# A change to a kernel

A Trainium2 kernel in raw Bass. Each change is traced through the code before it is run; then its result is given, and at the end why.

## The reference

~~~python
import numpy as np
import jax
import jax.numpy as jnp
def _softmax(x, axis=-1):
    return jax.nn.softmax(x, axis=axis)
def _gelu(x):
    return jax.nn.gelu(x, approximate=True)
def _silu(x):
    return jax.nn.silu(x)
def _sigmoid(x):
    return jax.nn.sigmoid(x)
def _layernorm(x, axis=-1, eps=1e-05):
    m = jnp.mean(x, axis=axis, keepdims=True)
    v = jnp.var(x, axis=axis, keepdims=True)
    return (x - m) / jnp.sqrt(v + eps)
def _scatter_add(tgt, idx, src, axis=0):
    return tgt.at[idx].add(src)
def _segment_sum(src, seg, n):
    return jax.ops.segment_sum(src, seg, n)
kernel_name = 'mk_recurrent_d1_jaxref_r8_d2db1f'
def setup_inputs(seed: int=0):
    np.random.seed(seed)
    _w = jnp.asarray
    def _L0_attn_setup():
        import jax, jax.numpy as jnp
        import numpy as np
        import math
        HIDDEN = 512
        NUM_HEADS = 32
        HEAD_DIM = HIDDEN // NUM_HEADS
        SCALE = 1.0 / HEAD_DIM
        def _alibi_slopes(n_heads: int) -> np.ndarray:
            cp2 = 2 ** math.floor(math.log2(n_heads))
            base = 2 ** (-2 ** (-(math.log2(cp2) - 3)))
            slopes = base ** np.arange(1, cp2 + 1, dtype=np.float32)
            if cp2 != n_heads:
                extra_base = 2 ** (-2 ** (-(math.log2(2 * cp2) - 3)))
                n_rem = min(cp2, n_heads - cp2)
                extra = extra_base ** np.arange(1, 1 + 2 * n_rem, 2, dtype=np.float32)
                slopes = np.concatenate([slopes, extra])
            return slopes.astype(np.float32)
        key = jax.random.key(seed)
        k1, k2, k3, k4, k5 = jax.random.split(key, 5)
        B, S = (2, 256)
        return {'hidden_states': jax.random.normal(k1, (B, S, HIDDEN), dtype=jnp.float32), 'w_attn': jax.random.normal(k2, (HIDDEN, 3 * HIDDEN), dtype=jnp.float32) * 0.02, 'b_attn': jnp.zeros((3 * HIDDEN,), dtype=jnp.float32), 'w_proj': jax.random.normal(k3, (HIDDEN, HIDDEN), dtype=jnp.float32) * 0.02, 'b_proj': jnp.zeros((HIDDEN,), dtype=jnp.float32)}
    _L0_attn_in = _L0_attn_setup()
    def _L0_ffn_setup():
        import jax, jax.numpy as jnp
        import numpy as np
        B, T, D_IN, D_OUT = (8, 256, 512, 512)
        N_LORAS, RANK = (16, 32)
        SCALING = 1.0
        key = jax.random.key(seed)
        ks = jax.random.split(key, 8)
        std = 1.0 / D_IN ** 0.5
        x = jax.random.normal(ks[0], (B, T, D_IN), dtype=jnp.float32)
        idx = jax.random.randint(ks[1], (B,), 0, N_LORAS)
        gate = jax.nn.one_hot(idx, N_LORAS, dtype=jnp.float32)
        kernel = jax.random.normal(ks[2], (D_IN, D_OUT), dtype=jnp.float32) * std
        bias = jnp.zeros((D_OUT,), dtype=jnp.float32)
        lora_A = jax.random.normal(ks[3], (N_LORAS, RANK, D_IN), dtype=jnp.float32) * std
        lora_B = jax.random.normal(ks[4], (N_LORAS, D_OUT, RANK), dtype=jnp.float32) * 0.01
        lora_A_shared = jax.random.normal(ks[5], (RANK, D_IN), dtype=jnp.float32) * std
        lora_B_shared = jax.random.normal(ks[6], (D_OUT, RANK), dtype=jnp.float32) * 0.01
        return {'x': x, 'gate': gate, 'kernel': kernel, 'bias': bias, 'lora_A': lora_A, 'lora_B': lora_B, 'lora_A_shared': lora_A_shared, 'lora_B_shared': lora_B_shared}
    _L0_ffn_in = _L0_ffn_setup()
    _d = {'L0_attn_hidden_states': _L0_attn_in['hidden_states'], 'L0_attn_w_attn': _L0_attn_in['w_attn'], 'L0_attn_b_attn': _L0_attn_in['b_attn'], 'L0_attn_w_proj': _L0_attn_in['w_proj'], 'L0_attn_b_proj': _L0_attn_in['b_proj'], 'L0_ffn_gate': _L0_ffn_in['gate'], 'L0_ffn_kernel': _L0_ffn_in['kernel'], 'L0_ffn_bias': _L0_ffn_in['bias'], 'L0_ffn_lora_A': _L0_ffn_in['lora_A'], 'L0_ffn_lora_B': _L0_ffn_in['lora_B'], 'L0_ffn_lora_A_shared': _L0_ffn_in['lora_A_shared'], 'L0_ffn_lora_B_shared': _L0_ffn_in['lora_B_shared']}
    _x0 = _d['L0_attn_hidden_states']
    _d['L0_attn_hidden_states'] = jax.random.normal(jax.random.fold_in(jax.random.key(seed), 1), (2, 1024, 512), dtype=_x0.dtype)
    del _x0
    return _d
def reference(L0_attn_hidden_states, L0_attn_w_attn, L0_attn_b_attn, L0_attn_w_proj, L0_attn_b_proj, L0_ffn_gate, L0_ffn_kernel, L0_ffn_bias, L0_ffn_lora_A, L0_ffn_lora_B, L0_ffn_lora_A_shared, L0_ffn_lora_B_shared):
    def _L0_attn_ref(hidden_states, w_attn, b_attn, w_proj, b_proj):
        import jax, jax.numpy as jnp
        import numpy as np
        import math
        HIDDEN = 512
        NUM_HEADS = 32
        HEAD_DIM = HIDDEN // NUM_HEADS
        SCALE = 1.0 / HEAD_DIM
        def _alibi_slopes(n_heads: int) -> np.ndarray:
            cp2 = 2 ** math.floor(math.log2(n_heads))
            base = 2 ** (-2 ** (-(math.log2(cp2) - 3)))
            slopes = base ** np.arange(1, cp2 + 1, dtype=np.float32)
            if cp2 != n_heads:
                extra_base = 2 ** (-2 ** (-(math.log2(2 * cp2) - 3)))
                n_rem = min(cp2, n_heads - cp2)
                extra = extra_base ** np.arange(1, 1 + 2 * n_rem, 2, dtype=np.float32)
                slopes = np.concatenate([slopes, extra])
            return slopes.astype(np.float32)
        B, S, _ = hidden_states.shape
        H, D = (NUM_HEADS, HEAD_DIM)
        qkv = hidden_states @ w_attn + b_attn
        q, k, v = jnp.split(qkv, 3, axis=-1)
        q = q.reshape(B, S, H, D)
        k = k.reshape(B, S, H, D)
        v = v.reshape(B, S, H, D)
        scores = jnp.einsum('bqhd,bkhd->bhqk', q, k) * SCALE
        slopes = jnp.asarray(_alibi_slopes(H))
        pos = jnp.arange(S)
        rel = pos[None, :] - pos[:, None]
        bias = slopes[:, None, None] * rel[None, :, :]
        causal = rel <= 0
        scores = jnp.where(causal[None, None], scores + bias[None], -jnp.inf)
        attn = jax.nn.softmax(scores, axis=-1)
        out = jnp.einsum('bhqk,bkhd->bqhd', attn, v).reshape(B, S, HIDDEN)
        return out @ w_proj + b_proj
    def _L0_ffn_ref(x, gate, kernel, bias, lora_A, lora_B, lora_A_shared, lora_B_shared):
        import jax, jax.numpy as jnp
        import numpy as np
        B, T, D_IN, D_OUT = (8, 256, 512, 512)
        N_LORAS, RANK = (16, 32)
        SCALING = 1.0
        base_out = jnp.matmul(x, kernel) + bias
        b = gate.shape[0]
        x_flat = x.reshape(b, -1, x.shape[-1])
        A_eff = jnp.einsum('bn,nri->bri', gate, lora_A)
        B_eff = jnp.einsum('bn,nor->bor', gate, lora_B)
        Ax = jnp.einsum('bri,bti->btr', A_eff, x_flat)
        delta_flat = jnp.einsum('bor,btr->bto', B_eff, Ax)
        Ax_s = jnp.einsum('ri,bti->btr', lora_A_shared, x_flat)
        delta_flat = delta_flat + jnp.einsum('or,btr->bto', lora_B_shared, Ax_s)
        delta = delta_flat.reshape(x.shape[:-1] + (kernel.shape[-1],))
        return base_out + (SCALING * delta).astype(base_out.dtype)
    x = L0_attn_hidden_states
    xn = _layernorm(x, axis=-1)
    s = _L0_attn_ref(xn, L0_attn_w_attn, L0_attn_b_attn, L0_attn_w_proj, L0_attn_b_proj)
    g = _silu(_L0_ffn_ref(xn, L0_ffn_gate, L0_ffn_kernel, L0_ffn_bias, L0_ffn_lora_A, L0_ffn_lora_B, L0_ffn_lora_A_shared, L0_ffn_lora_B_shared))
    x = x + s * g
    return x
_drawn_inputs = setup_inputs
def setup_inputs(seed=0):
    import zlib
    import numpy as np
    out = dict(_drawn_inputs(seed))
    spreads = {'L0_attn_b_attn': (0.0, 0.304), 'L0_attn_b_proj': (0.0, 0.1), 'L0_ffn_bias': (0.0, 2.0)}
    factors = {'L0_ffn_gate': 8.0,
     'L0_ffn_lora_A': 8.0,
     'L0_ffn_lora_B': 8.0,
     'L0_ffn_lora_A_shared': 29.329,
     'L0_ffn_lora_B_shared': 29.511,
     'L0_ffn_kernel': 8.0}
    for name, (base, spread) in spreads.items():
        noise = np.random.default_rng([zlib.crc32(name.encode()), seed]).standard_normal(out[name].shape)
        drawn = base * np.exp(spread * noise) if base else spread * noise
        out[name] = jnp.asarray(drawn.astype(out[name].dtype))
    for name, factor in factors.items():
        out[name] = (out[name] * factor).astype(out[name].dtype)
    return out
~~~

## The kernel

This version passes the check below. Parts that the changes do not touch are left out, as marked.

~~~python
from contextlib import ExitStack
import concourse.bass as bass
from concourse import mybir
F32 = mybir.dt.float32
BF16 = mybir.dt.bfloat16
F16 = mybir.dt.float16
I32 = mybir.dt.int32
ALU = mybir.AluOpType
AX = mybir.AxisListType
ACT = mybir.ActivationFunctionType
P = 128
BATCH, SEQ, HID = 2, 1024, 512
TOK = BATCH * SEQ
HEADS = 32
# ... lines 15 to 17 left out
DT_HEADS = P // HD
DTS = HEADS // DT_HEADS
STEPS = 4
CH = 512
CHUNKS = SEQ // CH
QT = SEQ // P
CT = CH // P
PIECES = 3
HALF = 64
PAIRS = HG // 2
# ... lines 28 to 46 left out
W_SCALE = 2.0 ** 14
EXPONENT = 0x7F800000
SMALLEST = 1e-18
VC = 2 * HD
LORAS, RANK, GROUPS = 16, 32, 8
GTOK = TOK // GROUPS
NR = LORAS * RANK
RC = 2 * RANK
UNITS = [(c, kb) for c in range(CHUNKS) for kb in range(CT * (c + 1))]
NU = len(UNITS)
SLOTS = 8
ROW = [t % 2 * (QT // 2) + t // 2 for t in range(QT)]
def slots(t, at):
    return ROW[t] * SLOTS + at
FILLS = [(((4, 0, 4),), slots(4, 0)), (((0, 0, 1), (2, 0, 3)), slots(0, 7)), (((5, 0, 4),), slots(5, 2)),
         (((1, 0, 2), (3, 0, 2)), slots(1, 6)), (((6, 0, 4),), slots(6, 3)), (((4, 4, 1), (6, 4, 3)), slots(4, 7)),
         (((7, 0, 4),), slots(7, 0)), (((3, 2, 2), (5, 4, 2)), slots(3, 6)), (((7, 4, 4),), slots(7, 4))]
MAXES = [(2 * pair + half, f) for pair in range(PAIRS) for f in range(len(FILLS)) for half in range(2)]
NM = len(MAXES)
PER_UNIT = NM // NU
HALF_U, HALF_M = NU // 2, NM // 2
RING = 3
QUARTER = CH // 2
PER_FFN = 4
GATE_ORDER = [4 * i + t for i in range(TOK // P // 4) for t in (0, 2, 1, 3)]
FIRST_MAXES = [(0, i) for i in range(NM)] + [(1, i) for i in range(HALF_M)]
PARTS = [(dt, b, 0, CHUNKS, DT_HEADS) for dt in range(DTS) for b in range(BATCH)][:-1]\
    + [(DTS - 1, BATCH - 1, 1, 1, HG), (DTS - 1, BATCH - 1, 0, 1, DT_HEADS)]
LAST = len(PARTS) - 1
ROUND_ODD = LAST - 1
LINKS = 3
NT = TOK // P
QK_AT = (3, 7)
NEG_AT = -(-NM // PER_FFN)
INVERSE_AT, NORMAL_AT = (CT, 2), (7, 5)
LAST_AT = {ROUND_ODD: (1, 5), LAST: (6, 9)}
WP_AT = 12
AHEAD, BY_ACT, BUFFERS = 14, 9, 5
THIRDS = range(KT - 1)
def firsts(i):
    return [(i, k) for k in THIRDS]
PROJ_AT = {(1, 0): firsts(0), (1, 2): firsts(1), (1, 4): firsts(2), (1, 6): firsts(3),
           (2, 0): firsts(4), (2, 2): firsts(5), (2, 4): firsts(6), (2, 6): firsts(7), (2, 8): firsts(8),
           (2, 9): [(0, 3), (1, 3)], (2, 10): [(2, 3), (3, 3)], (2, 11): [(4, 3), (5, 3)], (3, 0): [(6, 3), (7, 3)]}
for n in range(1, 10, 2):
# ... lines 92 to 113 stand in the diff
    def __init__(self, trip, u):
        last = trip == DTS - 1
        after = STEPS - 1 - u if last else STEPS
        self.near, self.far = after >= 1, after >= 2
        self.qk = after >= 3
        self.v = after >= 2 and (trip or u)
        self.neg = after >= 1
class Tally:
    def __init__(self, n=0):
        self.n = n
    def add(self, k=1):
        self.n += k
        return self.n
def attention_and_gate(nc, x, w_qk, w_v, b_qk, b_v, w_proj, b_proj, gate, w_ffn, b_ffn, lora_a, lora_b,
                       lora_as, lora_bs, ident_d, ident16_d, identb_d, mask_d, maskb_d, alibi_d, pick_d, ones_d, out):
    ctx = ExitStack()
    with ctx:
        def sb(name, shape, dt):
            return ctx.enter_context(nc.sbuf_tensor(name, shape, dt))
        def sem(name):
            return ctx.enter_context(nc.semaphore(name))
        sums_d = nc.dram_tensor("sums_d", [HEADS, TOK], F32, kind="Internal").ap()
        inv_d = nc.dram_tensor("inv_d", [HEADS, TOK], F32, kind="Internal").ap()
        alibi16_d = nc.dram_tensor("alibi16_d", [HEADS // HG, 2, PIECES, PAIRS * SEQ], F16, kind="Internal").ap()
        g_d = nc.dram_tensor("g_d", [TOK, HID], F32, kind="Internal").ap()
        xs = sb("xs", [P, HALVES, KT, TOK], F16)
        att = sb("att", [P, KT, TOK], F32)
        qks = [sb(f"qks{i}", [P, 2, PAIRS, SEQ], F16) for i in range(STEPS)]
        sc = [sb(f"sc{i}", [P, 2 * PAIRS, SEQ], F16) for i in range(STEPS)]
        va = [sb(f"va{b}", [P, QT, DT_HEADS, VC], F32) for b in range(BATCH)]
        probs = [sb(f"probs{i}", [P, HG, CH], F32) for i in range(3)]
        wqk = [sb(f"wqk{g}", [P, KT, P], F32) for g in range(2)]
        wv = sb("wv", [P, KT, P], F32)
        wqks = [sb(f"wqks{g}", [P, HALVES, KT, P], F16) for g in range(2)]
        wvs = sb("wvs", [P, HALVES, KT, P], F16)
        largest = sb("largest", [P, 8], F32)
        onesf = sb("onesf", [8, P], F32)
        diag = sb("diag", [8, 8], F32)
        bound = sb("bound", [P, 6], F32)
        power = sb("power", [P, 6], F32)
        inverse_p = sb("inverse_p", [P, 6], F32)
        scale = sb("scale", [P, 6], F32)
        back = sb("back", [P, 6], F32)
# ... lines 157 to 161 left out
        bqk_all = sb("bqk_all", [2 * DTS, P], F32)
# ... lines 163 to 167 left out
        qk = sb("qk", [P, SEQ], F32)
# ... lines 169 to 186 left out
        inv_t = sb("inv_t", [P, 2, 64], F32)
# ... lines 188 to 285 left out
        def q_of(u, half, rows, pair, lo, hi):
            return qks[u][rows_of(half, rows), 0, pair, lo:hi]
        def k_of(u, half, rows, pair, lo, hi):
            return qks[u][rows_of(half, rows), 1, pair, lo:hi]
# ... lines 290 to 299 left out
        alibi_in = junk[:, :, :].rearrange("p a b -> p (a b)")[0:DTS * 2 * PIECES * HG, :]
# ... lines 301 to 339 left out
        def repeated(a, at, n):
            return bass.AP(tensor=a.tensor, offset=a.offset, ap=[*a.ap[:at], [0, n], *a.ap[at:]])
# ... lines 342 to 346 left out
        def _(sp):
# ... lines 348 to 363 left out
            sp.dma_start(watt[:, 0:4 * SEQ], w_qk.rearrange("g (k a) n -> (g k) (a n)", k=P // (2 * DTS))).then_inc(s_watt[0], 16)
# ... lines 365 to 414 left out
            def store_raw(trip, u, c):
# ... lines 416 to 419 left out
                at = b * SEQ + c * CH
                sp.dma_start(att[g * 64:(g + 1) * 64, bass.ds(dt, 1), at:at + CH],
                             raw[c][0:P:2, :]).then_inc(s_raw[c], 16)
                sp.dma_start(sums_d[bass.ds(dt * DT_HEADS + g * HG, HG), at:at + CH],
                             raw[c][1:P:VC, :]).then_inc(s_raw[c], 16)
            sp.wait_ge(s_unit, 1)
            for half in range(2):
                sp.dma_start(alibi16_d[:, half].rearrange("g a (h n) -> g a h n", h=PAIRS),
                             alibi_out[half:DTS * 2 * PIECES * HG:2, :]).then_inc(s_alibi, 16)
# ... lines 429 to 448 left out
            def stretches(t, p):
                dt, b, c, chunks, heads = PARTS[p]
                at = b * SEQ + c * CH
                return t[dt * DT_HEADS:dt * DT_HEADS + heads, at:at + chunks * CH]\
# ... lines 453 to 473 left out
            def outputs(lo, hi):
                for i in range(lo, hi):
                    pooled = sum(j <= i for j in END_POOL)
# ... lines 477 to 481 left out
            def early_loads(trip, u):
                if trip < DTS - 1 and u < 2:
                    load_wqk(u, trip + 1)
                if trip < DTS - 1 and u == 2:
                    sp.wait_ge(s_wlo, 4 + 3 * trip)
                    load_wv(trip + 1)
            def step(trip, u, last):
                plan = Plan(trip, u)
                p = part_before(trip, u)
                if plan.v:
# ... lines 492 to 494 left out
                if last and u == 2:
                    store_inverses(p)
                    inverses(p)
                if last and u == 3:
# ... lines 499 to 501 left out
                if trip == DTS - 2 and u == 3:
# ... lines 503 to 507 left out
                if last and u == 1:
                    load_four(xt, x, 1)
                store_raw(trip, u, 0)
                if p is not None and not (last and u == 2):
                    store_inverses(p)
                    inverses(p)
                if plan.neg:
                    neg_rows(trip, u + 1)
                if plan.qk:
# ... lines 517 to 520 left out
                if last and u == 2:
# ... lines 522 to 524 left out
                if last and u == 1:
                    sp.wait_ge(s_v, vs.n)
                    load_four(gt, g_d, 1)
                if last and u == 3:
# ... lines 529 to 535 left out
            for trip in range(DTS - 1):
                for u in range(STEPS):
                    step(trip, u, False)
            for u in range(STEPS):
                step(DTS - 1, u, True)
# ... lines 541 to 543 left out
        def _(pe):
# ... lines 545 to 611 left out
            def next_bank(banks, freed, tally, again=False):
                bank = turn.n % RING
                if users[bank]:
                    before, count = users[bank]
                    pe.wait_ge(before, count)
# ... lines 617 to 653 left out
            def max_pair(trip, ahead, i):
                u = ahead % STEPS
                h, f = MAXES[i]
                pair = h // 2
# ... lines 658 to 662 left out
                at = 0
                for t, first, segments in runs:
                    w = segments * P
                    own = first + segments - 1 == t
                    last = at + w == CH
                    for half in range(2):
                        m = pe.matmul(to[half][:, at:at + w], q_of(u, half, ROWS_MAX, pair, t * P, (t + 1) * P),
                                      k_of(u, half, ROWS_MAX, pair, first * P, first * P + w), start=True,
                                      stop=not own)
                        if last and not own:
                            m.then_inc(s_mx, 1)
                    at += w
                    if own:
                        for e in range(2):
                            lo = at - P + e * HALF
                            for half in range(2):
# ... lines 679 to 681 left out
                                if last and e == 1:
# ... lines 683 to 691 left out
            def score_part(trip, u, n, pair):
                c, kb = UNITS[n]
                w = width(n)
                if n == 0 and pair == 0:
# ... lines 696 to 698 left out
                for j in range(2):
                    m = pe.matmul(stp[pairs.n % 2][:, j, 0:w], k_of(u, j, ROWS_ALL, pair, kb * P, (kb + 1) * P),
                                  q_of(u, j, ROWS_ALL, pair, (c + 1) * CH - w, (c + 1) * CH), start=True,
# ... lines 702 to 711 left out
            def pv_part(trip, u, n):
                c, kb = UNITS[n]
                w = width(n)
                g, b = u % 2, u // 2
                exps.add(2)
                pe.wait_ge(s_exp, exps.n + 2)
                if kb == 0:
                    chunks.add()
                    pe.wait_ge(s_acc_free, chunks.n)
                for h in range(HG):
                    m = pe.matmul(accp[VC * h:VC * (h + 1), CH - w:CH], va[b][:, kb, g * HG + h, :],
                                  probs[(exps.n // 2 - 1) % 3][:, h, 0:w], start=(kb == 0),
                                  stop=(n == NU - 1 or UNITS[n + 1][0] != c))
                m.then_inc(s_pv, 1)
# ... lines 726 to 756 left out
                            m = pe.matmul(ring[i][j * RC:(j + 1) * RC, 0:GTOK], acat[:, aa, k, g, :],
                                          xs[:, xa, k, g * GTOK:(g + 1) * GTOK],
                                          start=(k == 0 and (aa, xa) == PASSES[0]),
                                          stop=(k == KT - 1 and (aa, xa) == PASSES[-1]))
                m.then_inc(s_ax, 1)
            pe.wait_ge(s_const, 16 * 4)
            splits.add()
            pe.wait_ge(s_wlo, splits.n)
            pe.wait_ge(s_bcat, 16 * (GROUPS + 2))
            todo = list(FIRST_MAXES)
            for i in range(NT):
                tile = GATE_ORDER[i]
                if i == 0:
                    pe.wait_ge(s_axe, 4)
                if i >= 4:
                    pe.wait_ge(s_z, i - 3)
                for k in range(KT):
                    for wa, xa in PASSES:
                        pe.matmul(ring[i % 4], xs[:, xa, k, tile * P:(tile + 1) * P], wfs[:, wa, k, :],
                                  start=(k == 0 and (wa, xa) == PASSES[0]), stop=False)
                    if todo and k % 2:
                        max_pair(0, *todo.pop(0))
                        todo.pop(0)
                if i % 2:
                    for n in (i - 1, i):
                        g, at = GATE_ORDER[n] // 2, GATE_ORDER[n] % 2 * P
                        rows = rows_of(g % 2, RC)
                        pe.matmul(ring[n % 4], axT[rows, g // 2 * GTOK + at:g // 2 * GTOK + at + P], bcat[rows, g // 2, :],
                                  start=False, stop=True).then_inc(s_ff, 1)
                if i in QK_AT:
                    qk_all(2, QK_AT.index(i))
                if i == NEG_AT + 1:
                    neg_part(0)
                if i == NT - 2:
                    assert not todo
                    at_all.append(next_bank(scale_banks, s_bound, Tally()))
                    in_row(1, 2)
            on_all(1, 2)
            assert not todo
            pe.sem_inc(s_pv, 3)
            pe.wait_ge(s_z, NT - 2)
            score_part(0, 0, 0, 0)
            for t in range(CT):
                v_part(0, 1, 0, t, CT)
# ... lines 801 to 807 stand in the diff
                if what == "v" and plan.v and part < 2:
                    v_part(trip, (u // 2 + 1) % 2, 4 * (u % 2) + 2 * at[0], part, 2)
                if what == "neg" and plan.neg and part == 2:
                    neg_part(trip, not plan.far)
            def projected(i, k):
                to = (ahead_banks if i < AHEAD and k < KT - 1 else last_banks)[i]
                b, c = i // QT, i % QT // CT
                at = i % CT * P
                first = KT - 1 if i < AHEAD and k == KT - 1 else 0
                last = KT - 2 if i < AHEAD and k < KT - 1 else KT - 1
                for wa, xa in PASSES:
                    m = pe.matmul(to[:, :], atp[:, k, b, c, xa, at:at + P], wpp[wa][:, k, :],
                                  start=(k == first and (wa, xa) == PASSES[0]),
                                  stop=(k == last and (wa, xa) == PASSES[-1]))
                if k == KT - 1:
                    m.then_inc(s_op, 1)
                elif k == last:
                    m.then_inc(s_ahead, 1)
            def split_parts(n):
                pe.wait_ge(s_athi, n)
                pe.wait_ge(s_atlo, n)
            def in_ring(i, k):
                if (i, k) == (0, 0):
                    pe.wait_ge(s_wpp, 1)
                    split_parts(2 * (DTS - 1) - 1)
                if (i, k) == (QT, 0):
                    split_parts(2 * (DTS - 1))
                if (i, k) == (0, KT - 1):
                    split_parts(2 * (DTS - 1) + 1)
                if k == 0 and i < BY_ACT:
                    ahead_banks[i] = next_bank([], s_part_act, Tally(i))
                elif k == 0:
                    ahead_banks[i] = next_bank([], s_part_dve, Tally(i - BY_ACT))
                elif k == KT - 1:
                    last_banks[i] = next_bank([], s_y, Tally(i))
                projected(i, k)
# ... lines 844 to 872 stand in the diff
                    step(trip, u, False)
            for u in range(STEPS):
                step(DTS - 1, u, True)
            def all_of(*parts):
                for i, k in parts:
                    projected(i, k)
            split_parts(2 * DTS)
            for i in (8, 9):
                in_ring(i, KT - 1)
            pe.wait_ge(s_acc_free, chunks.n + 1)
            for t in range(CT):
                m = pe.matmul(accp[:, t * HG:(t + 1) * HG], raw[CHUNKS - 1][:, t * P:(t + 1) * P], ident[:, 1:P:VC],
                              start=True, stop=True)
            m.then_inc(s_sel, 1)
            in_ring(10, KT - 1)
            pe.wait_ge(s_exp, 2 + pairs.n)
            for i, bank in zip((11, 14, 15, 12), ring):
                last_banks[i] = bank
            all_of((11, KT - 1))
            pe.wait_ge(s_selinv, 2)
            for t in range(CT):
                m = pe.matmul(accp[HALF:P, t * P:(t + 1) * P], inv_rows[:, t, :], ident[:, :], start=True, stop=True)
            m.then_inc(s_spread, 1)
            all_of(*firsts(14), *firsts(15))
            pe.wait_ge(s_endhi, 1)
            pe.wait_ge(s_endlo, 1)
            all_of((12, KT - 1))
            in_ring(13, KT - 1)
            all_of((14, KT - 1), (15, KT - 1))
        @block.scalar
        def _(act):
            def roots(i):
                act.wait_ge(s_var, i + 1)
                act.activation(std[:, :], meanvar[:, :, 1], ACT.Sqrt, scale=1 / X_SCALE ** 2).then_inc(s_std, 1)
            def first_pieces(i):
                for t in range(4):
                    act.wait_ge(s_xn, 4 * i + t + 1)
                    act.activation(xp[i][:, 0, t, :], xin[i][:, t, :], ACT.Copy).then_inc(s_xhi, 1)
            scalings = Tally()
            def weights_out(trip, pieces_t, whole, weight_scale, s, count):
                flat = whole[:, :, :].rearrange("p k n -> p (k n)")
                act.wait_ge(s, count)
                act.activation(flat, flat, ACT.Identity, scale=weight_scale).then_inc(s_wscaled, 1)
# ... lines 916 to 934 left out
            def qk_out(trip, ahead, lo, n):
# ... lines 936 to 939 left out
                act.activation(qk[:, lo:lo + n], bank[:, 0:n], ACT.Identity, bias=bqk[g][:, 0:1], scale=qk_back[:, 0:1])\
# ... lines 941 to 962 left out
                act.wait_ge(s_bscaled, bscales.n)
            def wv_out(trip):
                vloads.add(16)
                weights_out(trip, wvs, wv, scale[:, 1:2], s_wv, vloads.n)
            roots(0)
            first_pieces(0)
            roots(1)
            transposed(0)
            first_pieces(1)
            transposed(1)
            act.wait_ge(s_scale, 1)
            wqk_out(0, 0)
            wv_out(0)
            roots(2)
            wqk_out(0, 1)
            first_pieces(2)
            qk_out(0, 0, 0, CH)
            roots(3)
            transposed(2)
            qk_out(0, 0, CH, CH)
            first_pieces(3)
            v_out(0, 0, 0, 4)
            transposed(3)
            v_out(0, 0, 4, 4)
            act.wait_ge(s_scale, 2)
            weights_out(0, wfs, wf, scale[:, 2:3], s_wf, 48)
            for c in range(CHUNKS):
                qk_out(0, 1, c * CH, CH)
            for i in range(4):
                act.wait_ge(s_ax, i + 1)
                act.activation(axT[:, i * GTOK:(i + 1) * GTOK], ring[i][:, 0:GTOK], ACT.Identity,
                               scale=ratio[:, :]).then_inc(s_axe, 1)
            act.sem_inc(s_exp, 2)
            for i in range(NT):
                if i + 1 in QK_AT:
                    qk_out(0, 2, QK_AT.index(i + 1) * CH, CH)
                if i == NEG_AT:
                    neg_out(0)
                act.wait_ge(s_z, i + 1)
                if i == 8:
                    act.wait_ge(s_gst[0], 16 * 8)
                act.activation(g_t[i % 8], z_t[i % 2][:, :], ACT.Silu).then_inc(s_g, 1)
                act.wait_ge(s_g, i + 1)
# ... lines 1006 to 1012 stand in the diff
                    neg_out(trip)
                if what == "v" and plan.v:
                    v_out(trip, (u // 2 + 1) % 2, 4 * (u % 2) + 2 * at[0], 2)
            def part_out(i):
                act.wait_ge(s_ahead, i + 1)
                if i >= BUFFERS:
                    act.wait_ge(s_added, i + 1 - BUFFERS)
                act.activation(ahead_t[i % BUFFERS], ahead_banks[i][:, :], ACT.Identity, scale=back_proj[:, 0:1])\
                   .then_inc(s_part_act, 1)
            def step(trip, u, last):
                plan = Plan(trip, u)
                for n in range(NU):
                    w = width(n)
                    buf = probs[used.n % 3]
                    act.wait_ge(s_pv, used.n + 1)
                    for pair in range(2):
                        i = pairs.n
                        pairs.add()
# ... lines 1031 to 1039 stand in the diff
                        if pair == 0 and last and n:
                            for i, k in PROJ_AT.get((u, n - 1), ()):
                                if i < BY_ACT and k == KT - 2:
                                    part_out(i)
                    used.add()
                    if trip == u == n == 0:
                        v_out(0, 1, 0, CT)
                    if u == 0 and n < 2:
                        act.wait_ge(s_gst[1 + n], 16 * 4)
            for trip in range(DTS - 1):
                for u in range(STEPS):
                    step(trip, u, False)
            for u in range(STEPS):
                step(DTS - 1, u, True)
            act.wait_ge(s_am, LAST + 2)
            t, hi, lo, bias = pieces_at(ROUND_ODD)
            act.activation(hi, t, ACT.Identity, bias=bias).then_inc(s_endhi, 1)
        @block.vector
        def _(dve):
            larges = Tally()
            def link_large():
                larges.add()
                dve.wait_ge(s_large, larges.n)
            def largest_to(col, t, parts=P):
                dve.tensor_reduce(largest[0:parts, col:col + 1], t, AX.X, ALU.max, apply_absolute_value=True)\
                   .then_inc(s_large, 1)
                link_large()
            def over_all(n, i):
                dve.sem_inc(s_col, 1)
                over_row(n, i)
                dve.wait_ge(s_row, 2 * i + 2)
            def over_row(n, i):
                dve.wait_ge(s_row, 2 * i + 1)
                dve.tensor_reduce(largest[0:n, 7:8], at_all[i][0:n, 0:P], AX.X, ALU.max).then_inc(s_large, 1)
                link_large()
                dve.tensor_scalar(diag[0:n, 0:n], ident[0:n, 0:n], largest[0:n, 7:8], None, ALU.mult).then_inc(s_col, 1)
            def qk_units():
                dve.tensor_scalar(qk_scale[:, :], scale[:, 0:1], QK_TOP / W_SCALE, QK_CAP, ALU.mult, ALU.min)\
                   .then_inc(s_large, 1)
                dve.tensor_scalar(qk_unit[:, :], power[:, 0:1], 1 / QK_TOP, 1 / QK_CAP, ALU.mult, ALU.max)\
                   .then_inc(s_large, 1)
                larges.add()
                link_large()
                dve.tensor_scalar(alibi_unit[:, :], qk_scale[:, :], qk_scale[:, 0:1], None, ALU.mult).then_inc(s_large, 1)
# ... lines 1084 to 1087 left out
                dve.tensor_scalar(alibi_out, alibi_in, alibi_unit[0:DTS * 2 * PIECES * HG, 0:1], None, ALU.mult)\
                   .then_inc(s_unit, 1)
            def scales(lo, hi, then=None):
# ... lines 1091 to 1103 left out
                last = dve.tensor_scalar(scale[:, lo:hi], r, W_SCALE, None, ALU.mult)
                if then is None:
                    last.then_inc(s_scale, 1)
                else:
                    last.then_inc(s_large, 1)
                    link_large()
                    then()
            for i in range(4):
# ... lines 1112 to 1131 left out
                if i == 1:
# ... lines 1133 to 1136 left out
                    largest_to(2, bqk_all[:, :], 2 * DTS)
                    over_all(3, 0)
                    dve.tensor_reduce(bound[:, 1:2], at_all[0][:, P:P + 2], AX.X, ALU.max).then_inc(s_large, 1)
# ... lines 1140 to 1176 left out
            def pieces_of(to_hi, to_lo, what, hi_again):
                dve.tensor_scalar(to_hi, what, scale[:, 3:4], None, ALU.mult).then_inc(s_large, 1)
                link_large()
                return dve.scalar_tensor_tensor(out=to_lo, in0=what, scalar=scale[:, 3:4], in1=hi_again,
# ... lines 1181 to 1201 left out
            def max_part(trip, i):
# ... lines 1203 to 1206 left out
                at = (h % 2 * PAIRS + h // 2) * QT * SLOTS + FILLS[f][1]
                dve.tensor_reduce(tops[:, at:at + CT], bank[:, :].rearrange("p (s n) -> p s n", n=P), AX.X, ALU.max)\
                   .then_inc(s_mx_free, 1)
            def neg_part(trip, link):
                if link == 0:
# ... lines 1212 to 1216 left out
                    for r in range(2):
                        ins = dve.tensor_reduce(top[:, :].rearrange("p (h t r) -> p h t r", h=HG, r=2)[:, :, :, r],
                                                rows[:, :, r], AX.X, ALU.max)
                else:
                    dve.wait_ge(s_top, links.n)
                both = [t[:, :].rearrange("p (a b) -> p a b", a=2) for t in (top,)]\
                    + [negmax[:, :, a * PAIRS:(a + 1) * PAIRS, :].rearrange("p a b c -> p a (b c)") for a in range(HALVES)]
                if link == 1:
                    ins = dve.tensor_scalar(both[1], both[0], -1 / NEG_UNIT, None, ALU.mult)
                if link < LINKS - 1:
                    ins.then_inc(s_top, 1)
                    links.add()
                else:
                    dve.scalar_tensor_tensor(out=both[2], in0=both[0], scalar=-1 / NEG_UNIT, in1=both[1],
# ... lines 1231 to 1236 left out
                dve.wait_ge(s_raw[c], rawd.n)
                dve.tensor_copy(raw[c][:, :], accp[:, :]).then_inc(s_acc_free, 1)
            dve.wait_ge(s_const, 16 * 4)
            dve.wait_ge(s_fixed, 2)
            todo = list(FIRST_MAXES)
            def z_out(i):
                dve.wait_ge(s_ff, i + 1)
                if i >= 2:
                    dve.wait_ge(s_g, i - 1)
                dve.scalar_tensor_tensor(out=z_t[i % 2][:, :], in0=ring[i % 4], scalar=back[:, 2:3], in1=bfb[:, :],
                                         op0=ALU.mult, op1=ALU.add).then_inc(s_z, 1)
            for i in range(NT):
                for j in range(PER_FFN):
                    if todo:
                        max_part(0, todo.pop(0)[1])
                    if len(todo) == len(FIRST_MAXES) - NM and not negs.n:
                        for link in range(LINKS):
                            neg_part(0, link)
                    if j == 1 and i >= 2:
                        z_out(i - 2)
                    if j == 1 and i == WP_AT:
                        dve.wait_ge(s_wp, 16)
                        largest_to(0, wp.rearrange("p k o -> p (k o)"))
                        dve.sem_inc(s_col, 1)
                    if j == 1 and i == NT - 1:
                        over_row(1, 2)
                if i == 0:
                    dve.wait_ge(s_bcat, 16 * (GROUPS + 2))
                    dve.memset(va[1][:, :, :, :].rearrange("p t h (d e) -> p (t h d) e", e=2)[:, :, 1], 1.0)
            z_out(NT - 2)
            z_out(NT - 1)
            dve.wait_ge(s_row, 2 * 2 + 2)
            dve.tensor_copy(bound[:, 5:6], at_all[2][:, P:P + 1]).then_inc(s_bound, 1)
            dve.sem_inc(s_acc_free, 1)
            dve.wait_ge(s_bound, 1)
            scales(5, 6)
            dve.wait_ge(s_scale, 3)
            dve.tensor_scalar(back_proj[:, :], power[:, 4:5], power[:, 5:6], 1 / W_SCALE ** 2, ALU.mult, ALU.mult)\
                .then_inc(s_large, 1)
            link_large()
            dve.wait_ge(s_g, NT)
            def step(trip, u, last):
                plan = Plan(trip, u)
# ... lines 1280 to 1289 stand in the diff
                    p = part_before(trip, u)
                    if p is not None and n == INVERSE_AT[last and u == 2]:
                        inverse(p)
                    if p is not None and n == NORMAL_AT[last and u == 2]:
                        normalise(p)
                    if last and u == 3:
                        for p, (first, second) in LAST_AT.items():
                            if n == first:
                                inverse(p)
                            if n == second:
                                normalise(p)
                    if last:
                        for i, k in PROJ_AT.get((u, n), ()):
                            if k == KT - 1:
                                proj_out(i)
                            if k == KT - 2 and i >= BY_ACT:
                                part_out(i)
                acc_out(trip, 1)
            def inverse(p):
                dve.wait_ge(s_sums, 16 * (p + 1))
                dve.reciprocal(inv[p], sums[p]).then_inc(s_inv, 1)
            def normalise(p):
                dt, b, c, chunks, heads = PARTS[p]
                part = slice(c * CH, (c + chunks) * CH)
                rows = slice(0, heads * HD)
                dve.wait_ge(s_invb, 16 * (p + 1))
                to = invb[b][rows, part]
                dve.scalar_tensor_tensor(out=to, in0=att[rows, dt, b * SEQ + part.start:b * SEQ + part.stop],
                                         scalar=scale[rows, 4:5], in1=to, op0=ALU.mult, op1=ALU.mult).then_inc(s_am, 1)
            def part_out(i):
                dve.wait_ge(s_ahead, i + 1)
                dve.wait_ge(s_added, i + 1 - BUFFERS)
                dve.scalar_tensor_tensor(out=ahead_t[i % BUFFERS], in0=ahead_banks[i][:, :], scalar=back_proj[:, 0:1],
                                         in1=bfb[:, :], op0=ALU.mult, op1=ALU.add).then_inc(s_part_dve, 1)
            def proj_out(i):
                dve.wait_ge(s_op, i + 1)
                dve.wait_ge(s_added, i + 1)
                y, to = tile_of(gt, i), tile_of(xt, i)
                dve.scalar_tensor_tensor(out=y, in0=last_banks[i][:, :], scalar=back_proj[:, 0:1], in1=y,
                                         op0=ALU.mult, op1=ALU.mult).then_inc(s_y, 1)
                if i not in END_POOL:
                    dve.wait_ge(s_y, i + 1)
                    dve.tensor_tensor(to, y, to, ALU.add).then_inc(s_res, 1)
            for trip in range(DTS - 1):
                for u in range(STEPS):
                    step(trip, u, False)
            for u in range(STEPS):
                step(DTS - 1, u, True)
            half, at = slice(HALF, P), (BATCH - 1) * SEQ + CH
# ... lines 1339 to 1346 left out
            dve.scalar_tensor_tensor(out=invb[BATCH - 1][half, CH:SEQ], in0=att[half, DTS - 1, at:at + CH],
# ... lines 1348 to 1355 left out
        def _(pool):
# ... lines 1357 to 1359 left out
            def split(trip, fills):
                for c in range(CHUNKS):
                    part = slice(c * CH, (c + 1) * CH)
                    hi.add(fills)
                    pool.wait_ge(s_hi, hi.n)
                    if c == 0 and stacked.n:
                        pool.wait_ge(s_stack, stacked.n)
                    pool.tensor_copy(pieces[:, 0, part], qk[:, part]).then_inc(s_mid, 1)
                    mids.add()
                    pool.wait_ge(s_mid, mids.n)
                    pool.tensor_tensor(pieces[:, 1, part], qk[:, part], pieces[:, 0, part], ALU.subtract).then_inc(s_lo, 1)
                stacked.add(STACKED)
# ... lines 1372 to 1403 left out
            split(0, 1)
# ... lines 1405 to 1408 left out
            split(0, 1)
            split(0, 1)
# ... lines 1411 to 1427 left out
            def add_ahead(i):
# ... lines 1429 to 1438 left out
                elif i < AHEAD:
# ... lines 1440 to 1454 left out
            def step(trip, u, last):
                if not last and u < 2:
                    weights_split(trip, wqks[u], wqk[u])
                if not last and u == 2:
                    weights_split(trip, wvs, wv)
                if Plan(trip, u).qk:
                    split(trip, 2)
                if trip == 0 and u == 0:
                    split_proj()
                if last and u == 2:
# ... lines 1465 to 1467 left out
                if last and u:
                    for i in ((0, 1, 2, 3), (5, 6, 7, 8), (9, 10, 11))[u - 1]:
                        add_ahead(i)
            for trip in range(DTS - 1):
                for u in range(STEPS):
                    step(trip, u, False)
            for u in range(STEPS):
                step(DTS - 1, u, True)
# ... lines 1476 to 1510 left out
def kernel(**inputs):
# ... lines 1512 to 1519 left out
    args = {name: nc.dram_tensor(name, a.shape, mybir.dt.from_np(a.dtype), kind="ExternalInput").ap()
            for name, a in arrays.items()}
# ... lines 1522 to 1528 left out
~~~

## The check

Each version is built for the chip and then run in the instruction-level simulator with its race detector on. The run must end, and the outputs must be finite and agree with the reference within bounds. A version can fail by a data race, a semaphore race, a deadlock, NaN or inf, wrong values, a read of memory that it has not written, or a refusal by the build. The simulator fills memory that was never written with NaN and refuses most reads of bytes that still belong to an earlier tile.

## Change 1, to the kernel above

~~~diff
--- before.py
+++ after.py
@@ -92,22 +92,25 @@
     i = 9 + n // 2
     PROJ_AT[3, n], PROJ_AT[3, n + 1] = firsts(i)[:2], firsts(i)[2:]
 END_POOL = (12, 14)
-FILL = {0: ("qk", 0), 2: ("qk", 1), 4: ("qk", 2), 6: ("qk", 3), 7: ("neg",), 8: ("v", 0), 10: ("v", 1)}
-WEIGHTS_AT = 3
-EMPTY = {n + 1: what for n, what in FILL.items()}
+ORDERS = (("S0 X S1 M PV M", "S0 PV M S1", "S0 X M S1 PV M", "S0 X PV S1", "M S0 X M PV S1 M", "S0 X S1 M PV M",
+           "S0 S1 M PV M", "S0 S1 PV", "S0 M X S1 M PV M", "S0 S1 PV", "M S0 S1 PV M", "S0 PV S1 M"),
+          ("S0 X S1 M PV", "S0 M X S1 PV M") * (len(UNITS) // 2))
+FILLED = ({0: ("qk", 0), 2: ("qk", 1), 3: ("qk", 2), 4: ("qk", 3), 5: ("v", 0), 7: ("neg",), 8: ("v", 1)},
+          {0: ("qk", 0), 2: ("qk", 1), 4: ("qk", 2), 6: ("qk", 3), 7: ("neg",), 8: ("v", 0), 10: ("v", 1)})
+WQK_AT, WV_AT = 3, (1, 3)
 def width(n):
     c, kb = UNITS[n]
     return CH - max(0, kb - CT * c) * P
 def diagonal(n):
     c, kb = UNITS[n]
     return kb >= CT * c
-def count_of(n):
-    return 2 * PER_UNIT // 3 * (1 + n % 2)
-def maxes_of(n, near, far):
-    at = sum(map(count_of, range(n % HALF_U)))
-    if n < HALF_U:
-        return [(1, HALF_M + at + i) for i in range(0, count_of(n), 2)] if near else []
-    return [(2, at + i) for i in range(0, count_of(n), 2)] if far else []
+def pairs_of(last, n):
+    return ORDERS[last][n].split().count("M")
+def maxes_of(last, n, near, far):
+    at = sum(pairs_of(last, i) for i in range(n))
+    both = [(1, HALF_M + i) for i in range(0, HALF_M, 2)], [(2, i) for i in range(0, HALF_M, 2)]
+    wanted = (both[0] if near else [None] * (HALF_M // 2)) + (both[1] if far else [None] * (HALF_M // 2))
+    return [m for m in wanted[at:at + pairs_of(last, n)] if m]
 def rows_of(half, n):
     return slice(half * HALF, half * HALF + n)
 class Plan:
@@ -801,7 +804,7 @@
             pe.wait_ge(s_z, NT)
             score_part(0, 0, 0, 1)
             def fill(trip, u, n, plan, part):
-                what, *at = FILL.get(n, ("",))
+                what, *at = FILLED[trip == DTS - 1].get(n, ("",))
                 if what == "qk" and plan.qk and part < 2:
                     for k in range(KT // 2 * part, KT // 2 * (part + 1)):
                         qk_part(trip, u + 3, at[0] * QUARTER, QUARTER, k)
@@ -844,29 +847,24 @@
             def step(trip, u, last):
                 plan = Plan(trip, u)
                 for n in range(NU):
-                    todo = maxes_of(n, plan.near, plan.far)
-                    def scores(pair):
-                        if n < NU - 1:
+                    todo = maxes_of(last, n, plan.near, plan.far)
+                    for what in ORDERS[last][n].split():
+                        pair = what == "S1"
+                        if what in ("S0", "S1") and n < NU - 1:
                             score_part(trip, u, n + 1, pair)
-                        elif plan.neg:
+                        elif what in ("S0", "S1") and plan.neg:
                             score_part(trip, (u + 1) % STEPS, 0, pair)
-                    def maxes():
-                        if todo:
+                        if what == "M" and todo:
                             ahead, i = todo.pop(0)
                             max_pair(trip, u + ahead, i)
-                    scores(0)
-                    if n % 2:
-                        maxes()
-                    fill(trip, u, n, plan, 0)
-                    fill(trip, u, n, plan, 1)
-                    if last:
-                        for i, k in PROJ_AT.get((u, n), ()):
-                            in_ring(i, k)
-                    scores(1)
-                    if n % 2 == 0:
-                        maxes()
-                    pv_part(trip, u, n)
-                    maxes()
+                        if what == "X":
+                            fill(trip, u, n, plan, 0)
+                            fill(trip, u, n, plan, 1)
+                        if what == "X" and last:
+                            for i, k in PROJ_AT.get((u, n), ()):
+                                in_ring(i, k)
+                        if what == "PV":
+                            pv_part(trip, u, n)
                     fill(trip, u, n, plan, 2)
             for trip in range(DTS - 1):
                 for u in range(STEPS):
@@ -1006,7 +1004,7 @@
                 tile = GATE_ORDER[i]
                 act.dma_start(g_d[tile * P:(tile + 1) * P, :], g_t[i % 8]).then_inc(s_gst[max(0, i // 4 - 1)], 16)
             def empty(trip, u, n, plan):
-                what, *at = EMPTY.get(n, ("",))
+                what, *at = FILLED[trip == DTS - 1].get(n - 1, ("",))
                 if what == "qk" and plan.qk:
                     qk_out(trip, u + 3, at[0] * QUARTER, QUARTER)
                 if what == "neg" and plan.neg:
@@ -1031,9 +1029,9 @@
                         act.wait_ge(s_scores, pairs.n)
                         act.activation(buf[:, 2 * pair:2 * pair + 2, 0:w], stp[i % 2][:, :, 0:w], ACT.Exp,
                                        scale=exp_scale[:, 0:1]).then_inc(s_exp, 1)
-                        if pair == 0 and n == WEIGHTS_AT and not last and u < 2:
+                        if pair == 0 and n == WQK_AT and not last and u < 2:
                             wqk_out(trip, u)
-                        if pair == 0 and n == WEIGHTS_AT and not last and u == 2:
+                        if pair == 0 and n == WV_AT[last] and not last and u == 2:
                             wv_out(trip)
                         if pair == 0:
                             empty(trip, u, n, plan)
@@ -1280,10 +1278,11 @@
                 for n in range(NU):
                     if n == CT:
                         acc_out(trip, 0)
-                    todo = maxes_of(n, plan.near, plan.far)
-                    for j in range(count_of(n)):
-                        if plan.neg and n == HALF_U:
-                            for link in (0, 1) if j == 0 else (2,) if j == 1 else ():
+                    todo = maxes_of(last, n, plan.near, plan.far)
+                    for j in range(2 * pairs_of(last, n)):
+                        if plan.neg:
+                            done = j + 2 * sum(pairs_of(last, i) for i in range(n))
+                            for link in (0, 1) if done == HALF_M else (2,) if done == HALF_M + 1 else ():
                                 neg_part(trip, link)
                         if todo:
                             max_part(trip, todo[j // 2][1] + j % 2)
~~~

### Trace

**Step 1. Hunks in order.**
- Constants: `FILL`, `EMPTY` and `WEIGHTS_AT` become `ORDERS`, `FILLED`, `WQK_AT`, `WV_AT`. This sets the PE order of scores, fills, maxes and PV.
- `pairs_of` and `maxes_of(last, n, near, far)` replace `count_of`. They touch `tops` slots, ring banks, `s_mx` and `s_mx_free`.
- `fill` on PE: per-trip table; ring banks, `qk_part`, `v_part`, `neg_part`.
- PE `step`: interprets the strings; `stp`, `accp`, ring, `s_exp`, `s_pv`.
- ACT `empty`: table indexed by `n - 1`.
- ACT `step`: `wv_out` moves from unit 3 to unit 1; `wvs`, `s_wv`, `s_wscaled`.
- DVE `step`: number of maxes per unit, and place of the neg links.

**Step 2. Counts.** `UNITS` has 4 + 8 = 12 entries. `probs` holds `HG` heads and two score pairs, so HG = 4 and PAIRS = 2. `MAXES` has 2·9·2 = 36 entries and HALF_M = 18. Each M is one two-half pair, so 9 near and 9 far are needed. M's in `ORDERS[0]`: 2,1,2,0,3,2 = 10 and 2,0,3,0,2,1 = 8, total 18. `ORDERS[1]`: (1+2)·6 = 18. Every S0, S1 and PV occurs once in each string. None is lost or doubled.

**Step 3. Last trip.** The old even unit ran S0, fill, proj, S1, M, PV, and its second `maxes()` found an empty list. The odd unit ran S0, M, fill, proj, S1, PV, M. `ORDERS[1]` spells exactly that, and `FILLED[1]` equals the old `FILL`. The last trip issues the same stream as before.

**Step 4. Can `todo[j // 2]` overrun on DVE?** `maxes_of` drops `None`, so a unit holding one near pair and one absent far pair would give a list shorter than `pairs_of`. Unit 5 of `ORDERS[0]` holds pairs 8 and 9, which straddles. Near without far needs `after == 1`, met only at the last trip, u = 2. There the cumulative counts are 1,3,4,6,7,9, and the boundary falls at the end of unit 5. At u = 3 all are None. For other trips `after` is 4. No overrun.

**Step 5. Fills against X.** `FILLED[0]` keys 0,2,3,4,5,8 all have X in their strings. Key 7 is neg, needing only `fill(..., 2)`, which still runs at the end of every unit. PE order is qk0, qk1, qk2, qk3, v0, neg, v1. ACT takes them at units 1,3,4,5,6,8,9 in the same order. The four quarters still satisfy the two `hi.add(2)` waits of the Pool `split`.

**Step 6. Neg links.** For trips 0 to 2, `done` starts at 16 in unit 5 (8 pairs before it), over j = 0..3. At j = 2, `done` is 18: links 0 and 1 run after the ninth near pair and before far max 0 writes `tops`. Link 1 waits on `s_top`, so link 0's read of `tops` is complete by then. At j = 3 link 2 runs. The value 18 occurs once. In the last trip it occurs at unit 6, j = 0, as before. PE transposes at unit 7. Might that step rely on a bank wait to know `negmax` is ready? After unit 6's two M's (banks x,y then z,x) the neg takes y, whose user is far pair 1 (the second far pair), freed after link 2. It is covered even under that reading; the explicit wait lines are left out.

**Step 7. PE/ACT cycles.** The string "S0 PV M S1" (unit 1) puts PV(1) ahead of S1(2). PV(1) waits `s_exp` for both pairs of unit 1; those scores were issued in unit 0. ACT's own wait for unit n needs only PV(n-3), since `s_pv` starts at 3. Unit 3, "S0 X PV S1": PV(3) needs exp of unit 3 pair 1, issued in unit 2. ACT reaches it after `empty` of unit 3, which needs fill 2, already issued. S1(4) then follows. Unit 4 begins with M and may need fill 3's bank; ACT frees it in `empty(4)` after exp of S0(4), issued in unit 3. The final M of unit 4 may need fill 4's bank; S0(5) came earlier in that unit. Each X follows its S0, so every release has its score ahead of it.

**Step 8. PE/DVE cycles.** DVE's `acc_out(trip, 0)` stands before unit 4's maxes and needs PV(3), which PE issues in unit 3, before any unit 4 M. PV(4) waits `s_acc_free` from that copy, and no DVE max between them is missing a producer. Unit 11 is "S0 PV S1 M"; DVE does its two maxes, then `acc_out(trip, 1)`. The next PV(0) comes later on PE. `inverse` at 4 and `normalise` at 7 still run in units without maxes, because they sit outside the j loop.

**Step 9. First trip ring.** `v_part(0, 1, 0, t, CT)` holds one bank, released by ACT after both exps of unit 0. In unit 0 X takes a second bank, and the first M takes the third and the v bank. The exps of unit 0 depend only on scores issued before the step. The second M wants X's bank, freed by `empty(1)` after S0(1). No wait closes on itself.

**Step 10. Earlier wv_out.** `WV_AT[last]` with `not last` is 1. At u = 2, ACT overwrites `wvs`, last read by u = 1's v1 fill in unit 8; ACT drained that fill in `v_out` at unit 9, so the reads finished. PE's next use is u = 2 unit 5, after Pool's `weights_split`, which stands first in Pool's u = 2 step and waits for nothing later. The load comes from `early_loads`, whose call site is left out. Had it followed `store_raw(trip, 2, 0)`, ACT's old wait in unit 3 would already have blocked exp pair 1 of unit 3, hence PV(3), hence that store. So it stands before the store, and unit 1 is no worse on that path.

**Step 11. Earlier v and qk.** `v_out` at unit 6 writes `va` of the other batch. At u = 2 that is `va[0]`, last read by PV 11 of u = 1; ACT's `s_pv` wait at unit 6 covers PV 3 of u = 2. At u = 0 it is `va[1]`, last read by the preceding u = 3, covered likewise. qk fills at u = 1 read `wqks[0]` while `wqk_out` rewrites `wqks[1]`, and the reverse at u = 0. Far pairs start in unit 5 on the stack of the previous step's qk; their wait is among the lines left out.

**Step 12. Operand form.** `pair = what == "S1"` is a Python bool passed to `k_of` and `q_of` as an index. `False == 0` satisfies the test in `score_part`. A bool is an int subclass, so it should index 0 or 1; how the builder treats it is not printed. A small risk of refusal remains.

**Step 13. Weighing.** No fault was found. The riskiest new access is ACT's earlier overwrite of `wvs` at unit 1 of u = 2, closed by `v_out` at unit 9 of u = 1 on the same engine. The remaining doubts are the bool index and the unseen waits. The forecast is a pass.

Verdict before the run: it passes the check (chance of passing: 86 in 100).

### Result

The version passed the check. It also gave the right result on a Trainium2 chip.

## Why change 1 passed

A near version produced NaN or inf:

~~~text
NonfiniteError: inv_t has 256 nonfinite elements, 3.125%
~~~

From that version to this one:

~~~diff
--- before.py
+++ after.py
@@ -1281,6 +1281,7 @@
                     todo = maxes_of(last, n, plan.near, plan.far)
                     for j in range(2 * pairs_of(last, n)):
-                        if plan.neg and n == HALF_U:
-                            for link in (0, 1) if j == 0 else (2,) if j == 1 else ():
+                        if plan.neg:
+                            done = j + 2 * sum(pairs_of(last, i) for i in range(n))
+                            for link in (0, 1) if done == HALF_M else (2,) if done == HALF_M + 1 else ():
                                 neg_part(trip, link)
                         if todo:
~~~

The easiest break is in `tops`. In the passing kernel 18 single maxes (`HALF_M`) end with unit 5, so `n == HALF_U` marked the change from near to far. `ORDERS[0]` moves that change: units 0 to 4 hold 8 M's and unit 5 holds two, so the ninth near pair and the first far pair both fall in unit 5.

The line `done = j + 2 * sum(pairs_of(last, i) for i in range(n))` follows the count. In unit 5 it starts at 16, reaches 18 at `j == 2` and runs links 0 and 1 before `max_part` for the first far max. Link 2 runs at 19. The last trip still reaches 18 at unit 6, `j == 0`.

The near version kept `n == HALF_U`. Its links 0 and 1 ran after 20 single maxes, when the first far pair had written its `FILLS[0]` slots for heads 0 and 1. Link 0 then reduced maxima of step u + 2 together with those of step u + 1, and the later links made the `negmax` of step u + 1 from the result. A shift that is far too large makes exp underflow, a row sum becomes 0 and `dve.reciprocal` gives inf. That path to `inv_t` is likely; the message names only the buffer and its 256 elements. Every access stays ordered, which fits the absence of a race report. The rule comes from the code: slots are reduced before they are reused.

The trace in hindsight. The forecast was right. Step 6 decided it: 16 singles before unit 5, then links 0 and 1 at 18, before far max 0; link 2 at 19 follows that max but reads `top`, not `tops`. One false clause, in step 8: `inverse` at 4 and `normalise` at 7 "still run in units without maxes". Unit 4 of `ORDERS[0]` has three M's; of the two, only unit 7 has none. Its reason, that they sit outside the j loop, holds. Step 13 ranks the `wvs` overwrite as riskiest, while the near version shows that the neg links were. Steps 9, 10 and 11 lean on left-out lines: the bank use of `v_part`, the waits of `weights_split` and the call site of `early_loads`, and the wait for the stack. The pass settles those for the simulator, and the bool index of step 12 for the build; the reported chip run gave the right result.

To carry over. When work is redistributed over loop steps and a slot buffer is shared by two generations, recount where the first generation ends, and check that its reduction is tied to that count and not to the old loop index.
